# A change to a kernel

A Trainium2 kernel in Tile for eight cores. Each change is traced through the code before it is run; then its result is given, and at the end why.

## The inputs

From the reference program:

~~~python
kernel_name = 'mk_conv_seq_d2_conv_nchw512_r4_beae93'
~~~

The reference program's inputs, by name, type and shape, before any split over the cores:

~~~text
x: bfloat16 [16, 128, 32, 32]
L0_conv_norm_w: bfloat16 [128]
L0_conv_norm_b: bfloat16 [128]
L0_conv_qkv_w: bfloat16 [384, 128]
L0_conv_qkv_b: bfloat16 [384]
L0_conv_proj_w: bfloat16 [128, 128]
L0_conv_proj_b: bfloat16 [128]
L1_conv_norm1_w: bfloat16 [1, 128, 1, 1]
L1_conv_conv_w: bfloat16 [128, 128]
L1_conv_conv_b: bfloat16 [128]
L1_conv_norm2_w: bfloat16 [1, 128, 1, 1]
L1_conv_ffn_w1: bfloat16 [512, 128]
L1_conv_ffn_b1: bfloat16 [512]
L1_conv_ffn_w2: bfloat16 [128, 512]
L1_conv_ffn_b2: bfloat16 [128]
~~~

## The kernel

This version passes the check below.

~~~python
import concourse.bass as bass
import concourse.tile as tile
from concourse import mybir
from concourse.libnrt import (
    PhysicalAddress,
    get_dma_mask_from_physical,
    logical_to_physical_core_id,
)
F32 = mybir.dt.float32
BF16 = mybir.dt.bfloat16
I32 = mybir.dt.int32
ACTF = mybir.ActivationFunctionType
ALU = mybir.AluOpType
ET = mybir.EngineType
C = 128
L = 1024
NIMG = 2
BLOCKS = [(0, 0, 512), (0, 512, 512), (1, 0, 512), (1, 512, 256), (1, 768, 256)]
NB = len(BLOCKS)
LAG = 2
UG = 3
TAIL = [0, 4, 3, 4, 3, 4, 2, 3, 1, 4, 2, 3, 3, 2, 4, 0, 3, 2, 4, 2, 4, 1, 4, 3, 2, 4, 4, 3, 4]
WARM = (0, 6, 8)
SAFE = 82944.0
def input_shard_spec():
    return {"x": (("core_a", "core_b", "hbm"), None, None, None)}
def kernel(tc, ins, outs):
    nc = tc.nc
    ins = {k: v[tuple(slice(None) for _ in v.shape)] for k, v in ins.items()}
    out = outs[0][:, :, :, :]
    out_v = out.rearrange("(r i) c h w -> i c r (h w)", i=NIMG)
    x_v = ins["x"].rearrange("i c h w -> i c (h w)")
    from contextlib import ExitStack
    with ExitStack() as es:
        cst = es.enter_context(tc.tile_pool(name="cst", bufs=1))
        stg = es.enter_context(tc.tile_pool(name="stg", bufs=1))
        ppool = es.enter_context(tc.tile_pool(name="pp", bufs=6))
        wk = es.enter_context(tc.tile_pool(name="wk", bufs=2))
        wl = es.enter_context(tc.tile_pool(name="wl", bufs=1))
        fb = es.enter_context(tc.tile_pool(name="fb", bufs=2))
        ps_s = es.enter_context(
            tc.tile_pool(name="ps_s", bufs=2, space=bass.MemoryType.PSUM)
        )
        ps_m = es.enter_context(
            tc.tile_pool(name="ps_m", bufs=2, space=bass.MemoryType.PSUM)
        )
        def misc(shape=(C, 512), dt=F32):
            return ps_m.tile(list(shape), dt, name="misc", tag="m")
        def stile():
            return ps_s.tile([C, UG * 512], F32, name="sps", tag="s")
        recv = [stg.tile([C, 8, w], BF16, name=f"recv{b}") for b, (_, _, w) in enumerate(BLOCKS)]
        ysb = [stg.tile([C, w], BF16, name=f"ysb{b}") for b, (_, _, w) in enumerate(BLOCKS)]
        cc = es.enter_context(
            tc.collective(
                replica_groups=[list(range(8))],
                shared_outs=[r[:] for r in recv],
                sems=NB,
            )
        )
        ms = tc.manual_schedule(engines={ET.PE, ET.Activation, ET.DVE, ET.Pool})
        es.enter_context(ms)
        xs = [cst.tile([C, L], BF16, name=f"x{i}") for i in range(NIMG)]
        nc.sync.dma_start(out=xs[0][:, 0:512], in_=x_v[0, :, 0:512])
        nc.scalar.dma_start(out=xs[0][:, 512:1024], in_=x_v[0, :, 512:1024])
        qw_nat = cst.tile([C, 3, C], BF16, name="qw_nat")
        nc.sync.dma_start(
            out=qw_nat[:], in_=ins["L0_conv_qkv_w"].rearrange("(t p) c -> p t c", p=C)
        )
        NV = 11
        vecs = cst.tile([NV, C], BF16, name="vecs")
        vec_srcs = [
            ins["L0_conv_norm_w"],
            ins["L0_conv_norm_b"],
            ins["L0_conv_proj_b"],
            ins["L1_conv_conv_b"],
            ins["L1_conv_ffn_b2"],
            ins["L1_conv_norm1_w"].rearrange("a c h w -> (a c h w)"),
            ins["L1_conv_norm2_w"].rearrange("a c h w -> (a c h w)"),
        ]
        qb_row = cst.tile([1, 3 * C], BF16, name="qb_row")
        nc.scalar.dma_start(out=vecs[0:1, :], in_=vec_srcs[0][None, :])
        nc.sync.dma_start(out=vecs[1:2, :], in_=vec_srcs[1][None, :])
        nc.scalar.dma_start(out=qb_row[:], in_=ins["L0_conv_qkv_b"][None, :])
        nc.scalar.preload_act_table_set("exp_and_others")
        nc.sync.dma_start(out=xs[1][:], in_=x_v[1])
        for i in range(2, 7):
            nc.sync.dma_start(out=vecs[i : i + 1, :], in_=vec_srcs[i][None, :])
        nc.sync.dma_start(
            out=vecs[7:11, :], in_=ins["L1_conv_ffn_b1"].rearrange("(t c) -> t c", c=C)
        )
        pw_nat = cst.tile([C, C], BF16, name="pw_nat")
        nc.sync.dma_start(out=pw_nat[:], in_=ins["L0_conv_proj_w"])
        cw_nat = cst.tile([C, C], BF16, name="cw_nat")
        nc.sync.dma_start(out=cw_nat[:], in_=ins["L1_conv_conv_w"])
        w1_nat = cst.tile([C, 4, C], BF16, name="w1_nat")
        nc.sync.dma_start(
            out=w1_nat[:], in_=ins["L1_conv_ffn_w1"].rearrange("(t p) c -> p t c", p=C)
        )
        w2_nat = cst.tile([C, 4 * C], BF16, name="w2_nat")
        nc.sync.dma_start(out=w2_nat[:], in_=ins["L1_conv_ffn_w2"])
        ident = cst.tile([C, C], BF16, name="ident")
        identf = cst.tile([C, C], F32, name="identf")
        nc.gpsimd.memset(identf[:], 0.0)
        nc.gpsimd.affine_select(
            out=identf[:], in_=identf[:], compare_op=ALU.not_equal, fill=1.0, base=0,
            pattern=[[-1, C]], channel_multiplier=1,
        )
        neg_half = cst.tile([C, 8], F32, name="neg_half")
        nc.gpsimd.memset(neg_half[:], -0.5)
        vT = [[cst.tile([C, 4, 8, 32], BF16, name=f"vT{i}{h}") for h in range(2)] for i in range(NIMG)]
        pw_pad = cst.tile([C, 8, 32], BF16, name="pw_pad")
        mneg = cst.tile([C, 4, 4, 32], BF16, name="mneg")
        for h in range(2):
            nc.gpsimd.memset(vT[0][h][:, :, :, 16:32], 1.0)
        nc.gpsimd.memset(mneg[:], 0.0)
        nc.gpsimd.memset(pw_pad[:], 0.0)
        ones_b = cst.tile([C, C], BF16, name="ones_b")
        nc.vector.memset(ones_b[:], 1.0)
        junk = cst.tile([C, 512], BF16, name="junk")
        nc.vector.memset(junk[:], 0.0)
        mean_col = cst.tile([C, 1], BF16, name="mean_col")
        nc.vector.memset(mean_col[:], 1.0 / C)
        wqT = cst.tile([C, 8, 32], BF16, name="wqT")
        wkT = cst.tile([C, 8, 32], BF16, name="wkT")
        wvT = cst.tile([C, 8, 16], BF16, name="wvT")
        nc.vector.memset(wqT[:], 0.0)
        nc.vector.memset(wkT[:], 0.0)
        brow = cst.tile([1, 3, 8, 32], BF16, name="brow")
        nc.vector.memset(brow[:], 0.0)
        nc.vector.memset(brow[:, 1, :, 16:17], 1.0)
        nc.vector.tensor_copy(ident[:], identf[:])
        gsum = cst.tile([C, 32], F32, name="gsum")
        nc.vector.tensor_reduce(
            out=gsum[:], in_=identf[:].rearrange("p (g k) -> p g k", k=4),
            axis=mybir.AxisListType.X, op=ALU.add,
        )
        gmat = cst.tile([C, 32, 4], F32, name="gmat")
        nc.vector.tensor_scalar(
            out=gmat[:], in0=gsum[:, :, None].to_broadcast([C, 32, 4]),
            scalar1=0.25, scalar2=None, op0=ALU.mult,
        )
        hid = [[cst.tile([C, 512], BF16, name=f"hid{i}{h}") for h in range(2)] for i in range(NIMG)]
        qT = [
            [[cst.tile([C, 512], BF16, name=f"q{i}{g}{h}") for h in range(2)] for g in range(2)]
            for i in range(NIMG)
        ]
        kT = [
            [[cst.tile([C, 512], BF16, name=f"k{i}{g}{h}") for h in range(2)] for g in range(2)]
            for i in range(NIMG)
        ]
        vcol = cst.tile([C, NV], F32, name="vcol")
        bcol = cst.tile([C, 6], F32, name="bcol")
        bvb = cst.tile([C, 2], BF16, name="bvb")
        pbias = cst.tile([C, 1], F32, name="pbias")
        pwT = cst.tile([C, 2, C], BF16, name="pwT")
        cwT = cst.tile([C, C], BF16, name="cwT")
        w1T = cst.tile([C, 4 * C], BF16, name="w1T")
        w2T = cst.tile([C, 4, C], BF16, name="w2T")
        dsel = cst.tile([C, 4], BF16, name="dsel")
        hsel = cst.tile([C, 4], BF16, name="hsel")
        hselh = cst.tile([C, 4], F32, name="hselh")
        NW, NBB, PB, CB, B2, N1W, N2W, B1 = range(8)
        gnt = {}
        def gn_stats(i, h):
            if h == 0:
                gnt[i] = cst.tile([C, 2, 6], F32, name=f"bnst{i}")
            nc.vector.bn_stats(
                out=gnt[i][:, h, :], in_=xs[i][:, 512 * h : 512 * h + 512]
            )
        def gn_mm(i):
            st = gnt[i]
            mv = wk.tile([C, 2], F32, name="mv", tag="mv")
            nc.vector.bn_aggr(out=mv[:], in_=st[:].rearrange("p a b -> p (a b)"))
            st2 = wk.tile([C, 2], F32, name="st2", tag="st2")
            nc.vector.tensor_copy(st2[:, 0:1], mv[:, 0:1])
            nc.vector.scalar_tensor_tensor(
                out=st2[:, 1:2], in0=mv[:, 0:1], scalar=mv[:, 0:1], in1=mv[:, 1:2],
                op0=ALU.mult, op1=ALU.add,
            )
            gnt[i] = st2
        def gn_mm2(i):
            st2 = gnt[i]
            gps = misc((C, 2))
            nc.tensor.matmul(
                gps[:], lhsT=gmat[:].rearrange("p g k -> p (g k)"), rhs=st2[:],
                start=True, stop=True,
            )
            gm = wk.tile([C, 4], F32, name="gm", tag="gm")
            nc.vector.tensor_copy(gm[:, 0:2], gps[:])
            nc.vector.scalar_tensor_tensor(
                out=gm[:, 2:3], in0=gm[:, 0:1], scalar=gm[:, 0:1], in1=gm[:, 1:2],
                op0=ALU.mult, op1=ALU.subtract,
            )
            nc.vector.tensor_scalar(
                out=gm[:, 2:3], in0=gm[:, 2:3], scalar1=-1.0, scalar2=1e-5,
                op0=ALU.mult, op1=ALU.add,
            )
            rs = wk.tile([C, 3], F32, name="rs", tag="rs")
            nc.gpsimd.tensor_tensor(
                out=rs[:, 0:1], in0=gm[:, 2:3], in1=neg_half[:, 0:1], op=ALU.pow
            )
            gnt[i] = (gm, rs)
        def gn_scale(i):
            gm, rs = gnt[i]
            nc.vector.tensor_tensor(
                out=rs[:, 1:2], in0=rs[:, 0:1], in1=vcol[:, NW : NW + 1], op=ALU.mult
            )
            nc.vector.scalar_tensor_tensor(
                out=rs[:, 2:3], in0=gm[:, 0:1], scalar=rs[:, 1:2],
                in1=vcol[:, NBB : NBB + 1], op0=ALU.mult, op1=ALU.subtract,
            )
            for h in range(2):
                nc.vector.tensor_scalar(
                    out=hid[i][h][:],
                    in0=xs[i][:, 512 * h : 512 * h + 512],
                    scalar1=rs[:, 1:2], scalar2=rs[:, 2:3],
                    op0=ALU.mult, op1=ALU.subtract,
                )
        def qk_mm(dst_ps, i, s, g, h):
            w = (wqT, wkT)[s]
            nc.tensor.matmul(
                dst_ps,
                lhsT=w[:, 4 * g : 4 * g + 4, :].rearrange("c h k -> c (h k)"),
                rhs=hid[i][h][:], start=True, stop=True,
            )
        def qk_evac(src_ps, i, s, g, h, act=False):
            dst = (qT, kT)[s][i][g][h][:]
            bias = bcol[:, 2 * s + g : 2 * s + g + 1]
            if act:
                nc.scalar.activation(out=dst, in_=src_ps, func=ACTF.Identity, bias=bias)
            else:
                nc.vector.tensor_scalar(
                    out=dst, in0=src_ps, scalar1=bias, scalar2=None, op0=ALU.add,
                )
        def warm_up(sp, cols):
            nc.tensor.matmul(
                sp[:, 0:cols], lhsT=ones_b[:], rhs=junk[:, 0:cols],
                start=True, stop=True,
            )
        wt = stile()
        for r in range(22):
            warm_up(wt, 128)
        gn_stats(0, 0)
        gn_stats(0, 1)
        gn_mm(0)
        gn_mm2(0)
        for r in range(WARM[0]):
            warm_up(wt, 128)
        tp = misc((C, 3, C), BF16)
        for t in range(3):
            nc.tensor.transpose(tp[:, t, :], qw_nat[:, t, :], ident[:])
        tpv = tp[:].rearrange("c t (a) -> c (t a)").rearrange("c (h k) -> c h k", k=48)
        sa = misc((C, 256))
        vps = sa[:, 0:16].bitcast(BF16)
        nc.tensor.transpose(vps[:, 0:2], vecs[0:2, :], ident[0:2, 0:2])
        nc.vector.tensor_copy(wqT[:, :, 0:16], tpv[:, :, 0:16])
        nc.vector.tensor_copy(vcol[:, 0:2], vps[:, 0:2])
        qbv = qb_row[:].rearrange("p (h s k) -> p s h k", s=3, k=16)
        nc.vector.tensor_copy(brow[:, :, :, 0:16], qbv)
        nc.vector.tensor_copy(wkT[:, :, 0:16], tpv[:, :, 16:32])
        for s in range(3):
            for g in range(2):
                nc.tensor.matmul(
                    sa[:, 128 + 2 * s + g : 128 + 2 * s + g + 1],
                    lhsT=brow[:, s, 4 * g : 4 * g + 4, :].rearrange("p h k -> p (h k)"),
                    rhs=ones_b[0:1, 0:1],
                    start=True, stop=True,
                )
        for r in range(WARM[1]):
            warm_up(wt, 128)
        gn_scale(0)
        nc.vector.tensor_copy(bcol[:], sa[:, 128:134])
        nc.vector.tensor_copy(wvT[:], tpv[:, :, 32:48])
        sb = stile()
        sc = misc()
        qk_mm(sb[:, 0:512], 0, 0, 0, 0)
        qk_mm(sc[:], 0, 1, 0, 0)
        for r in range(WARM[2]):
            warm_up(wt, 128)
        qk_evac(sb[:, 0:512], 0, 0, 0, 0)
        qk_evac(sc[:], 0, 1, 0, 0, act=True)
        nc.vector.tensor_reduce(
            out=hselh[:], in_=identf[:].rearrange("p (j k) -> p j k", k=32),
            axis=mybir.AxisListType.X, op=ALU.add,
        )
        nc.vector.tensor_copy(hsel[:], hselh[:])
        nc.vector.tensor_copy(
            dsel[:], identf[:].rearrange("p (j k) -> p j k", k=32)[:, :, 16]
        )
        def f_qk(i, s, g, h):
            ps = misc()
            qk_mm(ps[:], i, s, g, h)
            qk_evac(ps[:], i, s, g, h)
        def f_v(i, half):
            ps = misc()
            for t in range(4):
                nc.tensor.matmul(
                    ps[:, 128 * t : 128 * t + 128],
                    lhsT=hid[i][half][:, 128 * t : 128 * t + 128],
                    rhs=wvT[:].rearrange("c h k -> c (h k)"),
                    start=True, stop=True,
                )
            nc.vector.tensor_copy(
                vT[i][half][:, :, :, 0:16],
                ps[:].rearrange("p (s h k) -> p s h k", s=4, h=8),
            )
        flag = [cst.tile([1, 1], I32, name=f"flag{i}") for i in range(NIMG)]
        nmx = [cst.tile([C, 2, 2, 2], F32, name=f"nmx{i}") for i in range(NIMG)]
        sqt = {}
        def f_square(i, s, g, h):
            src = (qT, kT)[s][i][g][h]
            t = wk.tile([C, 512], BF16, name="sq", tag=f"sq{s}{g}{h}", bufs=1)
            nc.vector.tensor_tensor(out=t[:], in0=src[:], in1=src[:], op=ALU.mult)
            sqt[(i, s, g, h)] = t
        def f_norm(i, parts):
            ps = misc((C, len(parts), 4, 4))
            for n_, (s, g, h) in enumerate(parts):
                for t in range(4):
                    nc.tensor.matmul(
                        ps[:, n_, t, :], lhsT=sqt[(i, s, g, h)][:, 128 * t : 128 * t + 128],
                        rhs=hsel[:], start=True, stop=True,
                    )
            for n_, (s, g, h) in enumerate(parts):
                nc.vector.tensor_reduce(
                    out=nmx[i][:, s, g, h : h + 1],
                    in_=ps[:, n_].rearrange("p t k -> p (t k)"),
                    axis=mybir.AxisListType.X, op=ALU.max,
                )
        def f_flag1(parts):
            mc = wk.tile([C, 2], BF16, name="mc", tag="mc")
            for s, ap in enumerate(parts):
                nc.vector.tensor_reduce(
                    out=mc[:, s : s + 1], in_=ap, axis=mybir.AxisListType.X, op=ALU.max
                )
            return mc
        def f_flag2(fl, mc):
            ps = misc((1, 2, C))
            for s in range(2):
                nc.tensor.matmul(
                    ps[:, s, :], lhsT=mc[:, s : s + 1], rhs=ident[:],
                    start=True, stop=True,
                )
            m2 = wk.tile([1, 4], F32, name="m2", tag="m2")
            nc.vector.tensor_reduce(
                out=m2[:, 0:2], in_=ps[:], axis=mybir.AxisListType.X, op=ALU.max,
            )
            nc.vector.tensor_tensor(
                out=m2[:, 2:3], in0=m2[:, 0:1], in1=m2[:, 1:2], op=ALU.mult
            )
            nc.vector.tensor_scalar(
                out=fl[:], in0=m2[:, 2:3], scalar1=SAFE, scalar2=None, op0=ALU.is_le,
            )
        def all_norms(i):
            return [nmx[i][:, s].rearrange("p g h -> p (g h)") for s in range(2)]
        def gen_pro0():
            f_v(0, 0)
            yield 0
            f_qk(0, 1, 0, 1)
            yield 1
            f_qk(0, 0, 1, 0)
            f_square(0, 0, 0, 0)
            f_square(0, 1, 0, 0)
            yield 1
            f_qk(0, 1, 1, 0)
            f_square(0, 1, 0, 1)
            f_square(0, 0, 1, 0)
            yield 1
            f_norm(0, [(0, 0, 0), (1, 0, 0), (1, 0, 1)])
            f_qk(0, 1, 1, 1)
            f_square(0, 1, 1, 0)
            yield 1
            f_norm(0, [(0, 1, 0), (1, 1, 0)])
            f_qk(0, 0, 0, 1)
            f_square(0, 1, 1, 1)
            yield 1
            f_v(0, 1)
            f_square(0, 0, 0, 1)
            yield 1
            f_norm(0, [(1, 1, 1), (0, 0, 1)])
            f_qk(0, 0, 1, 1)
            f_square(0, 0, 1, 1)
            yield 1
            f_norm(0, [(0, 1, 1)])
            mc = f_flag1(all_norms(0))
            yield 0
            f_flag2(flag[0], mc)
        def gen_w():
            vp = misc((C, 16), BF16)
            nc.tensor.transpose(vp[:, 0:NV], vecs[0:NV, :], ident[0:NV, 0:NV])
            nc.vector.tensor_copy(vcol[:, 2:NV], vp[:, 2:NV])
            nc.vector.tensor_copy(
                pw_pad[:, :, 0:16], pw_nat[:].rearrange("o (h k) -> o h k", k=16)
            )
            yield 1
            pp = misc((C, 2, C), BF16)
            for g in range(2):
                nc.tensor.transpose(
                    pp[:, g, :],
                    pw_pad[:, 4 * g : 4 * g + 4, :].rearrange("o h k -> o (h k)"),
                    ident[:],
                )
            nc.vector.tensor_copy(pwT[:], pp[:])
            nc.vector.tensor_copy(bvb[:], bcol[:, 4:6])
            yield 2
            pb = misc((C, 1))
            for g in range(2):
                nc.tensor.matmul(
                    pb[:], lhsT=pwT[:, g, :], rhs=bvb[:, g : g + 1],
                    start=(g == 0), stop=(g == 1),
                )
            nc.vector.tensor_tensor(
                out=pbias[:], in0=pb[:], in1=vcol[:, PB : PB + 1], op=ALU.add
            )
            yield 1
            cp = misc((C, C), BF16)
            nc.tensor.transpose(cp[:], cw_nat[:], ident[:])
            nc.vector.tensor_copy(cwT[:], cp[:])
            yield 1
            wp = misc((C, 4, C), BF16)
            for t in range(4):
                nc.tensor.transpose(wp[:, t, :], w1_nat[:, t, :], ident[:])
            nc.vector.tensor_scalar(
                out=w1T[:], in0=wp[:].rearrange("c t h -> c (t h)"),
                scalar1=vcol[:, N2W : N2W + 1], scalar2=None, op0=ALU.mult,
            )
            yield 1
            wp2 = misc((C, 4, C), BF16)
            for t in range(4):
                nc.tensor.transpose(wp2[:, t, :], w2_nat[:, C * t : C * t + C], ident[:])
            nc.vector.tensor_copy(w2T[:], wp2[:])
            yield 1
        def gen_img1():
            for h in range(2):
                nc.gpsimd.memset(vT[1][h][:, :, :, 16:32], 1.0)
            gn_stats(1, 0)
            gn_stats(1, 1)
            yield 1
            gn_mm(1)
            yield 1
            gn_mm2(1)
            yield 2
            gn_scale(1)
            yield 2
            for g in range(2):
                for s in range(2):
                    for h in range(2):
                        f_qk(1, s, g, h)
                        yield 1
                        f_square(1, s, g, h)
                f_v(1, g)
                yield 2
                f_norm(1, [(0, g, 0), (0, g, 1)])
                yield 1
                f_norm(1, [(1, g, 0), (1, g, 1)])
                yield 1
            mc = f_flag1(all_norms(1))
            yield 1
            f_flag2(flag[1], mc)
        def put_max(i, parts):
            for g, hf in parts:
                mxs = fb.tile([C, 4, 4], F32, name="mxs", tag="mxs")
                for j in range(4):
                    rows = slice(32 * j, 32 * j + 32)
                    for tt in range(4):
                        sp = stile()
                        for h in range(2):
                            nc.tensor.matmul(
                                sp[:, 512 * h : 512 * h + 512],
                                lhsT=qT[i][g][hf][rows, 128 * tt : 128 * tt + 128],
                                rhs=kT[i][g][h][rows, :],
                                start=True, stop=True,
                            )
                        nc.vector.tensor_reduce(
                            out=mxs[:, tt, j : j + 1], in_=sp[:, 0:1024],
                            axis=mybir.AxisListType.X, op=ALU.max,
                        )
                nc.vector.tensor_scalar(
                    out=mneg[:, :, :, 16], in0=mxs[:], scalar1=-1.0, scalar2=None,
                    op0=ALU.mult,
                )
                sp = stile()
                for tt in range(4):
                    nc.tensor.matmul(
                        sp[:, 128 * tt : 128 * tt + 128],
                        lhsT=mneg[:, tt].rearrange("p h k -> p (h k)"),
                        rhs=ident[:], start=True, stop=True,
                    )
                qs = qT[i][g][hf][:]
                nc.vector.tensor_tensor(out=qs, in0=sp[:, 0:512], in1=qs, op=ALU.add)
        def unless_safe(fl, engines):
            safe = nc.values_load(
                fl[:], engines=engines, min_val=0, max_val=1,
                skip_runtime_bounds_check_because="result of a comparison",
            )
            return tc.If(safe == 0, preferred_fallthrough_block=False)
        an_t = {}
        def gen_norm(b, g, pv):
            w = BLOCKS[b][2]
            nt = w // C
            pvs = wk.tile([C, 512], BF16, name="pvs", tag="pvs")
            nc.vector.tensor_copy(pvs[:, 0:w], pv[:, 0:w])
            yield 1
            dps = misc((C, 4, 4))
            for t in range(nt):
                nc.tensor.matmul(
                    dps[:, t, :], lhsT=pvs[:, C * t : C * t + C], rhs=dsel[:],
                    start=True, stop=True,
                )
            rt = wk.tile([C, 4, 4], F32, name="rt", tag="rt")
            nc.vector.reciprocal(rt[:, 0:nt], dps[:, 0:nt])
            rx = wk.tile([C, 4, 4, 32], BF16, name="rx", tag="rx")
            nc.gpsimd.tensor_copy(
                rx[:, 0:nt], rt[:, 0:nt, :, None].to_broadcast([C, nt, 4, 32])
            )
            yield 2
            rb = misc()
            for t in range(nt):
                nc.tensor.matmul(
                    rb[:, C * t : C * t + C],
                    lhsT=rx[:, t].rearrange("p j k -> p (j k)"),
                    rhs=ident[:], start=True, stop=True,
                )
            an = wk.tile([C, 512], BF16, name=f"an{g}", tag=f"an{g}")
            nc.vector.tensor_tensor(
                out=an[:, 0:w], in0=pvs[:, 0:w], in1=rb[:, 0:w], op=ALU.mult
            )
            an_t[(b, g)] = an
            yield 2
        def rms(b, src, nm, wcol=None):
            w = BLOCKS[b][2]
            nt = w // C
            sq = wk.tile([C, 512], BF16, name="rsq", tag="rsq")
            nc.vector.tensor_tensor(out=sq[:, 0:w], in0=src[:], in1=src[:], op=ALU.mult)
            yield 2
            mp = misc((C, 4))
            for t in range(nt):
                nc.tensor.matmul(
                    mp[:, t : t + 1], lhsT=sq[:, C * t : C * t + C], rhs=mean_col[:],
                    start=True, stop=True,
                )
            me = wk.tile([C, 4], F32, name="me", tag="me")
            nc.vector.tensor_scalar(
                out=me[:, 0:nt], in0=mp[:, 0:nt], scalar1=1e-8, scalar2=None, op0=ALU.add
            )
            rr = wk.tile([C, 4], BF16, name="rr", tag="rr")
            nc.gpsimd.tensor_tensor(
                out=rr[:, 0:nt], in0=me[:, 0:nt], in1=neg_half[:, 0:nt], op=ALU.pow
            )
            yield 3
            rb = misc()
            for t in range(nt):
                nc.tensor.matmul(
                    rb[:, C * t : C * t + C],
                    lhsT=rr[:, t : t + 1].to_broadcast([C, C]),
                    rhs=ident[:], start=True, stop=True,
                )
            xn = wl.tile([C, w], BF16, name=f"xn{nm}{b}")
            if wcol is None:
                nc.vector.tensor_tensor(out=xn[:], in0=src[:], in1=rb[:, 0:w], op=ALU.mult)
            else:
                nc.vector.scalar_tensor_tensor(
                    out=xn[:], in0=src[:], scalar=wcol, in1=rb[:, 0:w],
                    op0=ALU.mult, op1=ALU.mult,
                )
            rms_out[(b, nm)] = xn
        rms_out = {}
        def gen_l1(b):
            i, t0, w = BLOCKS[b]
            pp = misc()
            for g in range(2):
                nc.tensor.matmul(
                    pp[:, 0:w], lhsT=pwT[:, g, :], rhs=an_t[(b, g)][:, 0:w],
                    start=(g == 0), stop=(g == 1),
                )
            x1 = wl.tile([C, w], F32, name=f"x1{b}")
            nc.vector.scalar_tensor_tensor(
                out=x1[:], in0=pp[:, 0:w], scalar=pbias[:], in1=xs[i][:, t0 : t0 + w],
                op0=ALU.add, op1=ALU.add,
            )
            yield from rms(b, x1, "a", vcol[:, N1W : N1W + 1])
            yield "gate"
            h1 = wl.tile([C, w], BF16, name=f"h1{b}")
            nc.scalar.activation(out=h1[:], in_=rms_out[(b, "a")][:], func=ACTF.Gelu)
            yield 1
            cp = misc()
            nc.tensor.matmul(cp[:, 0:w], lhsT=cwT[:], rhs=h1[:], start=True, stop=True)
            x2 = wl.tile([C, w], F32, name=f"x2{b}")
            nc.vector.scalar_tensor_tensor(
                out=x2[:], in0=cp[:, 0:w], scalar=vcol[:, CB : CB + 1], in1=x1[:],
                op0=ALU.add, op1=ALU.add,
            )
            yield from rms(b, x2, "b")
            yield "gate"
            xn2 = rms_out[(b, "b")]
            h2 = wl.tile([C, 4, w], BF16, name=f"h2{b}")
            per = UG * 512 // w
            for t0_ in range(0, 4, per):
                n = min(per, 4 - t0_)
                fp = stile()
                for t in range(n):
                    o = fp[:, w * t : w * t + w]
                    nc.tensor.matmul(
                        o, lhsT=w1T[:, C * (t0_ + t) : C * (t0_ + t) + C], rhs=xn2[:],
                        start=True, stop=True,
                    )
                for t in range(n):
                    nc.scalar.activation(
                        out=h2[:, t0_ + t, :], in_=fp[:, w * t : w * t + w],
                        func=ACTF.Gelu, bias=vcol[:, B1 + t0_ + t : B1 + t0_ + t + 1],
                    )
            yield 2
            yp = misc()
            for t in range(4):
                nc.tensor.matmul(
                    yp[:, 0:w], lhsT=w2T[:, t, :], rhs=h2[:, t, :],
                    start=(t == 0), stop=(t == 3),
                )
            nc.vector.scalar_tensor_tensor(
                out=ysb[b][:], in0=yp[:, 0:w], scalar=vcol[:, B2 : B2 + 1], in1=x2[:],
                op0=ALU.add, op1=ALU.add,
            )
            send(b)
        def send(b):
            i, t0, w = BLOCKS[b]
            cols = slice(t0, t0 + w)
            for arm in tc.SwitchCoreId([ET.Pool, ET.SP]):
                rank = arm.logical % 8
                base = arm.logical - rank
                phys = [
                    logical_to_physical_core_id(base + r, arm.node_id_4)
                    for r in range(8)
                ]
                me = arm.pa.phys
                if rank == 0:
                    cc.wait_entry_barrier(synchronizes=[recv[b][:]])
                    nc.sync.dma_start(out=out_v[i, :, 0, cols], in_=ysb[b][:])
                    total = sum(
                        get_dma_mask_from_physical(phys[r], me).bit_count()
                        for r in range(1, 8)
                    )
                    cc.wait_inc(cc.sems[b], total, acquire=[recv[b][:]])
                    nc.sync.dma_start(
                        out=out_v[i, :, 1:8, cols], in_=recv[b][:, 1:8, :]
                    )
                else:
                    pa = PhysicalAddress.from_phys(phys[0], node_id=arm.node_id_4)
                    cc.remote_dma(
                        recv[b][:, rank, :], ysb[b][:],
                        remote_sem=cc.sems[b], pid=pa.pnc, routing_id=pa.rid,
                        dma_engine_mask=get_dma_mask_from_physical(me, phys[0]),
                    )
        units = [
            (b, g, sg, j)
            for b in range(NB) for g in range(2)
            for sg in range(8 * BLOCKS[b][2] // 512) for j in range(4)
        ]
        groups = [units[n : n + UG] for n in range(0, len(units), UG)]
        NS = len(groups)
        ptiles = {}
        pvt = {}
        last_step = {}
        for n, grp in enumerate(groups):
            for u in grp:
                last_step[u[0]] = n
        def emit_s(n, pt=None, warm=0):
            sp = stile()
            if warm:
                warm_up(sp, warm)
            for u, (b, g, sg, j) in enumerate(groups[n]):
                i, t0, w = BLOCKS[b]
                for k in range(512 // w):
                    st = sg * (512 // w) + k
                    nc.tensor.matmul(
                        sp[:, 512 * u + w * k : 512 * u + w * k + w],
                        lhsT=kT[i][g][st // 4][
                            32 * j : 32 * j + 32, 128 * (st % 4) : 128 * (st % 4) + 128
                        ],
                        rhs=qT[i][g][t0 // 512][32 * j : 32 * j + 32, t0 % 512 : t0 % 512 + w],
                        start=True, stop=True,
                    )
            if pt is None:
                pt = ppool.tile([C, UG * 512], BF16, name="pt", tag="pt")
            w = 512 * len(groups[n])
            nc.scalar.activation(
                out=pt[:, 0:w], in_=sp[:, 0:w], func=ACTF.Exp, scale=0.25
            )
            return pt
        def emit_pv(n, pt):
            for u, (b, g, sg, j) in enumerate(groups[n]):
                i, t0, w = BLOCKS[b]
                if (b, g) not in pvt:
                    pvt[(b, g)] = misc()
                pv = pvt[(b, g)]
                for k in range(512 // w):
                    st = sg * (512 // w) + k
                    nc.tensor.matmul(
                        pv[32 * j : 32 * j + 32, 0:w],
                        lhsT=vT[i][st // 4][:, st % 4, 4 * g + j, :],
                        rhs=pt[:, 512 * u + w * k : 512 * u + w * k + w],
                        start=(st == 0), stop=(st == 7),
                        skip_group_check=True,
                    )
                    if (st, j) == (7, 3):
                        post.append((b, g, pv))
        post = []
        fill = {}
        gated = {}
        def add(name, gen, n, prio):
            fill[name] = [gen, n, prio]
        def run(name, n):
            f = fill[name]
            r = next(f[0], "end")
            if r == "end":
                del fill[name]
            elif r == "gate":
                gated[name] = fill.pop(name)
            else:
                f[1] = n + r
            return r
        def open_gate(name, n):
            f = gated.pop(name)
            f[1] = n
            f[2] = 30 + name
            fill[name] = f
        def chain(b, g, pv):
            yield from gen_norm(b, g, pv)
            if g == 1:
                yield from gen_l1(b)
        def do_post(n):
            while post:
                b, g, pv = post.pop(0)
                name = b if g == 1 else (b, 0)
                add(name, chain(b, g, pv), n, -1)
                run(name, n)
                if g == 1:
                    fill[name][2] = 5 + b
        def fillers(n, k):
            for _ in range(k):
                ready = [(f[2], f[1], nm) for nm, f in fill.items() if f[1] <= n]
                if not ready:
                    return
                nm = min(ready, key=lambda r: r[0:2])[2]
                run(nm, n)
        G1 = 40
        MID = 62
        add("pro0", gen_pro0(), 0, -2)
        for n in range(NS):
            ptiles[n] = emit_s(n, warm=512 if n > 0 else 0)
            if n >= LAG:
                emit_pv(n - LAG, ptiles.pop(n - LAG))
            if n == 8:
                with unless_safe(flag[0], [ET.PE, ET.DVE, ET.Activation]):
                    put_max(0, [(0, 0)])
                    for r in range(n + 1):
                        if r in ptiles:
                            emit_s(r, ptiles[r])
                        else:
                            pt = fb.tile([C, UG * 512], BF16, name="rpt", tag="rpt")
                            emit_s(r, pt)
                            emit_pv(r, pt)
            if n == 9:
                with unless_safe(flag[0], [ET.PE, ET.DVE]):
                    put_max(0, [(1, 0)])
            if n == 15:
                with unless_safe(flag[0], [ET.PE, ET.DVE]):
                    put_max(0, [(0, 1), (1, 1)])
            if n == G1:
                assert "i1" not in fill, "i1"
                with unless_safe(flag[1], [ET.PE, ET.DVE]):
                    put_max(1, [(0, 0), (0, 1)])
            if n == G1 + 5:
                with unless_safe(flag[1], [ET.PE, ET.DVE]):
                    put_max(1, [(1, 0), (1, 1)])
            nb = len(post)
            do_post(n)
            if not nb:
                fillers(n, 2 if n in (0, 7) else 1)
            if n == 8:
                add("w", gen_w(), n, 0)
            if n == 8:
                add("i1", gen_img1(), n, -0.5)
            if n == MID:
                for nm in sorted(gated):
                    open_gate(nm, n)
                    run(nm, n)
        for n in range(NS - LAG, NS):
            emit_pv(n, ptiles.pop(n))
        do_post(NS)
        for nm in [z for z in fill if isinstance(z, tuple)]:
            while nm in fill:
                run(nm, NS)
        for b in TAIL:
            if b in gated:
                open_gate(b, NS)
            run(b, NS)
        assert not fill and not gated, (list(fill), list(gated))
~~~

## The check

Each version is built for the chip and then run in the instruction-level simulator with its race detector on. The run must end, and the outputs must be finite and agree with the reference within bounds. A version can fail by a data race, a semaphore race, a deadlock, NaN or inf, wrong values, a read of memory that it has not written, or a refusal by the build. The simulator fills memory that was never written with NaN and refuses most reads of bytes that still belong to an earlier tile. Tile gives a tile its slot at its first write; tiles of one tag take their slots in the order in which the code first writes them, while other ready work may be reordered; a deadlock over slots is found when the kernel is built. The race detector takes semaphore waits and drains, with what follows from them, as order. Queue order serves between TensorE's matmuls and transposes, except in the row-tile case below; on another engine it does not order a compute instruction's write after an earlier compute instruction's read, whatever the distance. It also counts as data races, when nothing orders them, two engines on one PSUM bank and 32-partition quadrant, reads included; two matmuls from different row tiles of one tiling mode into one bank and quadrant; and two Pool instructions in which different Q7 cores both read or both write the same 16 partitions, the cores being counted from each operand's start partition. A wait on an engine's compute instruction covers its earlier compute instructions. Most reads of SBUF or PSUM bytes last written under another tensor's name are refused, padding included.

## Change 1, to the kernel above

~~~diff
--- before.py
+++ after.py
@@ -21,6 +21,7 @@
 UG = 3
 TAIL = [0, 4, 3, 4, 3, 4, 2, 3, 1, 4, 2, 3, 3, 2, 4, 0, 3, 2, 4, 2, 4, 1, 4, 3, 2, 4, 4, 3, 4]
 WARM = (0, 6, 8)
+WARM_COLS = {False: 512, True: 256}
 SAFE = 82944.0
 def input_shard_spec():
     return {"x": (("core_a", "core_b", "hbm"), None, None, None)}
@@ -305,33 +306,28 @@
                 ps[:].rearrange("p (s h k) -> p s h k", s=4, h=8),
             )
         flag = [cst.tile([1, 1], I32, name=f"flag{i}") for i in range(NIMG)]
-        nmx = [cst.tile([C, 2, 2, 2], F32, name=f"nmx{i}") for i in range(NIMG)]
         sqt = {}
         def f_square(i, s, g, h):
             src = (qT, kT)[s][i][g][h]
             t = wk.tile([C, 512], BF16, name="sq", tag=f"sq{s}{g}{h}", bufs=1)
             nc.vector.tensor_tensor(out=t[:], in0=src[:], in1=src[:], op=ALU.mult)
             sqt[(i, s, g, h)] = t
-        def f_norm(i, parts):
-            ps = misc((C, len(parts), 4, 4))
-            for n_, (s, g, h) in enumerate(parts):
-                for t in range(4):
-                    nc.tensor.matmul(
-                        ps[:, n_, t, :], lhsT=sqt[(i, s, g, h)][:, 128 * t : 128 * t + 128],
-                        rhs=hsel[:], start=True, stop=True,
-                    )
-            for n_, (s, g, h) in enumerate(parts):
-                nc.vector.tensor_reduce(
-                    out=nmx[i][:, s, g, h : h + 1],
-                    in_=ps[:, n_].rearrange("p t k -> p (t k)"),
-                    axis=mybir.AxisListType.X, op=ALU.max,
-                )
-        def f_flag1(parts):
+        def f_norm(i):
+            ps = misc((C, 2, 2, 2, 4, 4))
+            for s in range(2):
+                for g in range(2):
+                    for h in range(2):
+                        for t in range(4):
+                            nc.tensor.matmul(
+                                ps[:, s, g, h, t, :],
+                                lhsT=sqt[(i, s, g, h)][:, 128 * t : 128 * t + 128],
+                                rhs=hsel[:], start=True, stop=True,
+                            )
             mc = wk.tile([C, 2], BF16, name="mc", tag="mc")
-            for s, ap in enumerate(parts):
-                nc.vector.tensor_reduce(
-                    out=mc[:, s : s + 1], in_=ap, axis=mybir.AxisListType.X, op=ALU.max
-                )
+            nc.vector.tensor_reduce(
+                out=mc[:], in_=ps[:].rearrange("p s g h t k -> p s (g h t k)"),
+                axis=mybir.AxisListType.X, op=ALU.max,
+            )
             return mc
         def f_flag2(fl, mc):
             ps = misc((1, 2, C))
@@ -350,8 +346,6 @@
             nc.vector.tensor_scalar(
                 out=fl[:], in0=m2[:, 2:3], scalar1=SAFE, scalar2=None, op0=ALU.is_le,
             )
-        def all_norms(i):
-            return [nmx[i][:, s].rearrange("p g h -> p (g h)") for s in range(2)]
         def gen_pro0():
             f_v(0, 0)
             yield 0
@@ -365,24 +359,20 @@
             f_square(0, 1, 0, 1)
             f_square(0, 0, 1, 0)
             yield 1
-            f_norm(0, [(0, 0, 0), (1, 0, 0), (1, 0, 1)])
             f_qk(0, 1, 1, 1)
             f_square(0, 1, 1, 0)
             yield 1
-            f_norm(0, [(0, 1, 0), (1, 1, 0)])
             f_qk(0, 0, 0, 1)
             f_square(0, 1, 1, 1)
             yield 1
             f_v(0, 1)
             f_square(0, 0, 0, 1)
             yield 1
-            f_norm(0, [(1, 1, 1), (0, 0, 1)])
             f_qk(0, 0, 1, 1)
             f_square(0, 0, 1, 1)
             yield 1
-            f_norm(0, [(0, 1, 1)])
-            mc = f_flag1(all_norms(0))
-            yield 0
+            mc = f_norm(0)
+            yield 1
             f_flag2(flag[0], mc)
         def gen_w():
             vp = misc((C, 16), BF16)
@@ -448,37 +438,36 @@
                         yield 1
                         f_square(1, s, g, h)
                 f_v(1, g)
-                yield 2
-                f_norm(1, [(0, g, 0), (0, g, 1)])
                 yield 1
-                f_norm(1, [(1, g, 0), (1, g, 1)])
-                yield 1
-            mc = f_flag1(all_norms(1))
-            yield 1
+            yield 1
+            mc = f_norm(1)
+            yield 2
             f_flag2(flag[1], mc)
         def put_max(i, parts):
             for g, hf in parts:
-                mxs = fb.tile([C, 4, 4], F32, name="mxs", tag="mxs")
+                mxs = fb.tile([C, 4, 4, 2], F32, name="mxs", tag="mxs")
                 for j in range(4):
                     rows = slice(32 * j, 32 * j + 32)
                     for tt in range(4):
-                        sp = stile()
                         for h in range(2):
+                            sp = misc()
                             nc.tensor.matmul(
-                                sp[:, 512 * h : 512 * h + 512],
-                                lhsT=qT[i][g][hf][rows, 128 * tt : 128 * tt + 128],
-                                rhs=kT[i][g][h][rows, :],
-                                start=True, stop=True,
+                                sp[:], lhsT=qT[i][g][hf][rows, 128 * tt : 128 * tt + 128],
+                                rhs=kT[i][g][h][rows, :], start=True, stop=True,
                             )
-                        nc.vector.tensor_reduce(
-                            out=mxs[:, tt, j : j + 1], in_=sp[:, 0:1024],
-                            axis=mybir.AxisListType.X, op=ALU.max,
-                        )
+                            nc.vector.tensor_reduce(
+                                out=mxs[:, tt, j, h : h + 1], in_=sp[:],
+                                axis=mybir.AxisListType.X, op=ALU.max,
+                            )
+                nc.vector.tensor_reduce(
+                    out=mneg[:, :, :, 16], in_=mxs[:], axis=mybir.AxisListType.X,
+                    op=ALU.max,
+                )
                 nc.vector.tensor_scalar(
-                    out=mneg[:, :, :, 16], in0=mxs[:], scalar1=-1.0, scalar2=None,
-                    op0=ALU.mult,
-                )
-                sp = stile()
+                    out=mneg[:, :, :, 16], in0=mneg[:, :, :, 16], scalar1=-1.0,
+                    scalar2=None, op0=ALU.mult,
+                )
+                sp = misc()
                 for tt in range(4):
                     nc.tensor.matmul(
                         sp[:, 128 * tt : 128 * tt + 128],
@@ -486,7 +475,7 @@
                         rhs=ident[:], start=True, stop=True,
                     )
                 qs = qT[i][g][hf][:]
-                nc.vector.tensor_tensor(out=qs, in0=sp[:, 0:512], in1=qs, op=ALU.add)
+                nc.vector.tensor_tensor(out=qs, in0=sp[:], in1=qs, op=ALU.add)
         def unless_safe(fl, engines):
             safe = nc.values_load(
                 fl[:], engines=engines, min_val=0, max_val=1,
@@ -654,7 +643,8 @@
             for b in range(NB) for g in range(2)
             for sg in range(8 * BLOCKS[b][2] // 512) for j in range(4)
         ]
-        groups = [units[n : n + UG] for n in range(0, len(units), UG)]
+        cuts = list(range(0, 32, UG)) + list(range(32, len(units) + UG, UG))
+        groups = [units[a:z] for a, z in zip(cuts[:-1], cuts[1:])]
         NS = len(groups)
         ptiles = {}
         pvt = {}
@@ -662,29 +652,36 @@
         for n, grp in enumerate(groups):
             for u in grp:
                 last_step[u[0]] = n
-        def emit_s(n, pt=None, warm=0):
+        def s_unit(dst, unit):
+            b, g, sg, j = unit
+            i, t0, w = BLOCKS[b]
+            for k in range(512 // w):
+                st = sg * (512 // w) + k
+                nc.tensor.matmul(
+                    dst[:, w * k : w * k + w],
+                    lhsT=kT[i][g][st // 4][
+                        32 * j : 32 * j + 32, 128 * (st % 4) : 128 * (st % 4) + 128
+                    ],
+                    rhs=qT[i][g][t0 // 512][32 * j : 32 * j + 32, t0 % 512 : t0 % 512 + w],
+                    start=True, stop=True,
+                )
+        def exp_act(dst, src):
+            nc.scalar.activation(out=dst, in_=src, func=ACTF.Exp, scale=0.25)
+        def emit_s(n, warm=0):
             sp = stile()
             if warm:
                 warm_up(sp, warm)
-            for u, (b, g, sg, j) in enumerate(groups[n]):
-                i, t0, w = BLOCKS[b]
-                for k in range(512 // w):
-                    st = sg * (512 // w) + k
-                    nc.tensor.matmul(
-                        sp[:, 512 * u + w * k : 512 * u + w * k + w],
-                        lhsT=kT[i][g][st // 4][
-                            32 * j : 32 * j + 32, 128 * (st % 4) : 128 * (st % 4) + 128
-                        ],
-                        rhs=qT[i][g][t0 // 512][32 * j : 32 * j + 32, t0 % 512 : t0 % 512 + w],
-                        start=True, stop=True,
-                    )
-            if pt is None:
-                pt = ppool.tile([C, UG * 512], BF16, name="pt", tag="pt")
+            for u, unit in enumerate(groups[n]):
+                s_unit(sp[:, 512 * u : 512 * u + 512], unit)
+            pt = ppool.tile([C, UG * 512], BF16, name="pt", tag="pt")
             w = 512 * len(groups[n])
-            nc.scalar.activation(
-                out=pt[:, 0:w], in_=sp[:, 0:w], func=ACTF.Exp, scale=0.25
-            )
+            exp_act(pt[:, 0:w], sp[:, 0:w])
             return pt
+        def redo_s(n, pt):
+            for u, unit in enumerate(groups[n]):
+                sp = misc()
+                s_unit(sp, unit)
+                exp_act(pt[:, 512 * u : 512 * u + 512], sp[:])
         def emit_pv(n, pt):
             for u, (b, g, sg, j) in enumerate(groups[n]):
                 i, t0, w = BLOCKS[b]
@@ -710,6 +707,7 @@
         def run(name, n):
             f = fill[name]
             r = next(f[0], "end")
+            print('LOG', n, name, r)
             if r == "end":
                 del fill[name]
             elif r == "gate":
@@ -735,33 +733,38 @@
                 if g == 1:
                     fill[name][2] = 5 + b
         def fillers(n, k):
+            big = False
             for _ in range(k):
                 ready = [(f[2], f[1], nm) for nm, f in fill.items() if f[1] <= n]
                 if not ready:
-                    return
+                    break
                 nm = min(ready, key=lambda r: r[0:2])[2]
+                big = big or nm in ("pro0", "i1") or isinstance(nm, int)
                 run(nm, n)
+            return big
         G1 = 40
         MID = 62
         add("pro0", gen_pro0(), 0, -2)
+        heavy = False
         for n in range(NS):
-            ptiles[n] = emit_s(n, warm=512 if n > 0 else 0)
+            ptiles[n] = emit_s(n, warm=WARM_COLS[heavy] if n > 0 else 0)
+            heavy = False
             if n >= LAG:
                 emit_pv(n - LAG, ptiles.pop(n - LAG))
-            if n == 8:
+            if n == 9:
                 with unless_safe(flag[0], [ET.PE, ET.DVE, ET.Activation]):
                     put_max(0, [(0, 0)])
                     for r in range(n + 1):
                         if r in ptiles:
-                            emit_s(r, ptiles[r])
+                            redo_s(r, ptiles[r])
                         else:
                             pt = fb.tile([C, UG * 512], BF16, name="rpt", tag="rpt")
-                            emit_s(r, pt)
+                            redo_s(r, pt)
                             emit_pv(r, pt)
-            if n == 9:
+            if n == 10:
                 with unless_safe(flag[0], [ET.PE, ET.DVE]):
                     put_max(0, [(1, 0)])
-            if n == 15:
+            if n == 16:
                 with unless_safe(flag[0], [ET.PE, ET.DVE]):
                     put_max(0, [(0, 1), (1, 1)])
             if n == G1:
@@ -774,10 +777,10 @@
             nb = len(post)
             do_post(n)
             if not nb:
-                fillers(n, 2 if n in (0, 7) else 1)
-            if n == 8:
+                heavy = fillers(n, 2 if n == 0 else 1)
+            if n == 9:
                 add("w", gen_w(), n, 0)
-            if n == 8:
+            if n == 7:
                 add("i1", gen_img1(), n, -0.5)
             if n == MID:
                 for nm in sorted(gated):
~~~

### Trace

1. The diff in order.
 - `WARM_COLS` is added.
 - `nmx`, `f_flag1` and `all_norms` go. `f_norm(i)` writes all eight norm parts into one `misc` tile and reduces it into `mc`.
 - `gen_pro0` and `gen_img1` have fewer or different yields.
 - `put_max` takes tag "m" instead of "s", `mxs` becomes `[C,4,4,2]`, and a reduce into `mneg` is followed by an in-place negate.
 - `groups` is cut at unit 32.
 - `emit_s` is split into `s_unit`, `exp_act` and `redo_s`, the last on tag "m".
 - `run` prints. `fillers` returns a bool that sets the warm-up width.
 - The `If` blocks move from 8, 9, 15 to 9, 10, 16. "w" is added at 9 and "i1" at 7.

2. Cuts. Units: 3 blocks x 64 + 2 x 32 = 256. The first range gives 0,3,...,30 (11 entries). The second gives 32,35,...,257 (76 entries). That is 87 cuts and 86 groups. Group 9 holds units 27-29, group 10 holds 30 and 31, group 11 starts at 32, and group 85 holds 254 and 255. No unit is lost or doubled, and NS stays 86. Group 10 has exp width 1024, and both banks are written.

3. `f_norm`: 2·2·2·4·4 fp32 = 512 B, inside one bank. All matmuls have K=128 and disjoint columns with `start=True`, and nothing accumulates across them, so clearing bits does no harm (the Trainium skill's PSUM page: `first_mm` clears bits, not data). The reduce gives `[C,2]`, matching `mc`. Are all eight squares of image 0 written by then? pro0 runs twice at n=0, then once at each of n=1..8. Squares come at n=1 (two), 2 (two), 3, 4, 5, 6: eight. The norm is at n=7 and the flag at n=8. The `If` at n=9 comes after that.

4. Square tags have `bufs=1`. Does image 1 reuse a slot too early? "i1" is added at n=7, but pro0 wins at n=8 with priority -2. The first `f_square(1,...)` is at n=18, long after the norm at n=7. Closed.

5. Is q changed at the right moment? At n=9 `ptiles` holds {8,9}, since `emit_pv(7)` popped 7. The redo covers r=0..9, units 0-29, all b0 g0; r=0..7 also redo PV, with st=0 restarting each column quadrant. Group 10 is emitted afterwards with the adjusted q. g=1 is adjusted at n=10 and first used by group 11, which is what the cut provides. Half 1 is adjusted at n=16; unit 64 is in group 21. Image 1 is adjusted at 40 and 45; units 128 and 160 are in groups 43 and 53. All are in time.

6. Slots of tag "m" (2 bufs). Inside the `If` at n=9, pv(0,0) holds one and the flag tile of n=8 has been reduced. Each `redo_s` or `put_max` tile is written, read and released before the next, so one slot is enough. At n=10, 16, 40 and 45 only one pv is live: at 45 pv(1,1) was copied out at n=44, leaving pv(2,0). Group 21 (units 62-64) opens pv(1,0) while pv(0,1) is live: two slots, and the copy in `do_post(23)` frees one. No cycle over slots.

7. Row tiles in one bank? `put_max` goes from j to j+1 in the same physical slot. The new tile waits for the DVE reduce of the old one, which waited for its matmul, so the two row tiles are ordered by a semaphore chain. In `redo_s` the ACT exp plays that part. Within `s_unit` both k use the same j. In `emit_s` each unit has its own bank. Warm-up with 256 columns is K=128, and the unit later writes all 512 columns, so exp reads written bytes.

8. `put_max` operands: every `mxs[:, tt, j, h]` is written, 32 elements. The reduce over X gives `[C,4,4]` into bf16 SBUF. The negate runs in place with identical access patterns, and negating after rounding gives the same value. The PSUM input of the last add is its only PSUM operand. The engines given to each `If` cover PE and DVE, plus Activation where exp is redone.

9. `run(b, NS)` raises KeyError on a finished block, and the final assert wants none left. `TAIL` is unchanged while the timing moved. Do the counts still match? `TAIL` has 0:2, 1:2, 2:6, 3:8, 4:11. A g=1 chain takes 12 runs with gates at 6 and 10. Posts fall at n = 12, 23, 34, 44, 55, 66, 71, 76, 82, then NS.

10. Hand run.
 - i1: 9, 10, 11, 14, 16, 18-22, 24-29, 31 (flag). It is gone before 40.
 - (0,0): 12, 13, 15, 17. w: 30, 32, 36, 38, 40, 41, 42. (1,0): 34, 35, 37, 39.
 - b0: 23, 33, 43, 45, 47, 50 gate. b1: 44, 46, 48, 51, 53, 57 gate. (2,0): 55, 56, 58, 60.
 - n=62 opens both. b0: 62, 63, 65, 68 gate. b1: 62, 64, 70, 80 gate.
 - b2: 66, 67, 69, 73, 75, 78 gate. (3,0): 71, 72, 74, 77.
 - b3: 76, 79, 81, 84. (4,0): 82, 83, 85 and one after the loop. b4: one at `do_post(NS)`.
 Left: b0 12-10=2, b1 2, b2 6, b3 8, b4 11. Exactly `TAIL`.

11. Do later w runs leave a reader ahead of its writer? `pwT` and `pbias` are written at 32 and 36; `pwT` is read at 36 by the matmuls that form `pbias`, and `gen_l1` first reads both at 45. `cwT`, `w1T` and `w2T` are read only after 62. `vcol` columns 0 and 1, used by `gn_scale(1)`, predate the loop.

12. Does the stretched b0 chain starve a 2-slot tag? `pvs` of (0,1) lives from 23 to 43, with (1,0) from 34 to 37, and the next is at 44: free. `rx` of (0,1) lives 33-43, of (1,0) 35-37, next at 46. `rr` of b1 lives 70-80 and of b2 75-78, next in the tail. `an0` holds (0,0) and (1,0); (2,0) comes at 58, after the read at 45. `rsq` of b0 and b1 are read at 65 and 70, next at 73. No cycle.

13. `heavy` is always a bool, so the dictionary lookup holds; `print` emits nothing to the chip.

14. The riskiest points are the fixed `TAIL` counts, closed by step 10, and tag "m" inside the `If`, closed by the release after each reduce or exp while one pv is live. No fault was found, so the forecast is that the version passes.

Verdict before the run: it passes the check (chance of passing: 88 in 100).

### Result

The version deadlocked.

~~~text
concourse.bass_interp.DeadlockException: Deadlock detected!
Tile misc_749 (needed by I-747, BassTileConditionalBlock from kernel.py::765) is waiting for a slot of tag 'm' of pool 'ps_m' (bufs=2); only 1 of that tag's slots is held (by misc_350), but this control-flow block can't start until as many are free as its body uses.
If the tiles on a line above must be live at the same time, raise bufs= for their tag or give some of them another tag.
Core 0, ins I-854, InstBNStatsAggregate from kernel.py::174 deadlocked waiting for instruction I-747, BassTileConditionalBlock from kernel.py::765 to start in instruction I-854
Core 0, ins I-856, InstTensorCopy from kernel.py::176 deadlocked waiting for instruction I-854, InstBNStatsAggregate from kernel.py::174 to complete in instruction I-856
Core 0, ins I-857, InstTensorScalarPtr from kernel.py::177 deadlocked waiting for instruction I-854, InstBNStatsAggregate from kernel.py::174 to complete in instruction I-857
Core 0, ins I-857, InstTensorScalarPtr from kernel.py::177 deadlocked waiting for instruction I-856, InstTensorCopy from kernel.py::176 to start in instruction I-857
Core 0, ins I-859, InstMatmult from kernel.py::237 deadlocked waiting for instruction I-747, BassTileConditionalBlock from kernel.py::765 to start in instruction I-859
Core 0, ins I-860, InstMatmult from kernel.py::660 deadlocked waiting for instruction I-852, InstTensorTensor from kernel.py::478 to complete in instruction I-860
Core 0, ins I-860, InstMatmult from kernel.py::660 deadlocked waiting for instruction I-859, InstMatmult from kernel.py::237 to start in instruction I-860
Core 0, ins I-861, InstMatmult from kernel.py::660 deadlocked waiting for instruction I-852, InstTensorTensor from kernel.py::478 to complete in instruction I-861
Core 0, ins I-861, InstMatmult from kernel.py::660 deadlocked waiting for instruction I-860, InstMatmult from kernel.py::660 to start in instruction I-861
Core 0, ins I-861, InstMatmult from kernel.py::660 deadloc
~~~

## Trying a fix

The message is cut, but its line 765 is complete: the `If` at n = 10, holding `put_max(0, [(1, 0)])`, cannot start. The change moved `put_max` from `stile()` to `misc()`. Its consecutive h tiles can take both slots of tag "m", and the block needs its body's count free before it starts. misc_350 holds one; it is likely pv(0,0), opened at n = 2 and finished by group 10's PV at n = 12, behind the block. The blocks at 16, 40 and 45 also meet a live pv, and `redo_s` at 9 draws on "m" too. The bodies can take a tag with no holder across the block. Tag "s" fits: each `emit_s` tile ends at its exp. More "m" slots would not: 2·3 + 2 banks fill PSUM.

~~~diff
--- before.py
+++ after.py
@@ -451,11 +451,11 @@
                     for tt in range(4):
                         for h in range(2):
-                            sp = misc()
+                            sp = stile()
                             nc.tensor.matmul(
-                                sp[:], lhsT=qT[i][g][hf][rows, 128 * tt : 128 * tt + 128],
+                                sp[:, 0:512], lhsT=qT[i][g][hf][rows, 128 * tt : 128 * tt + 128],
                                 rhs=kT[i][g][h][rows, :], start=True, stop=True,
                             )
                             nc.vector.tensor_reduce(
-                                out=mxs[:, tt, j, h : h + 1], in_=sp[:],
+                                out=mxs[:, tt, j, h : h + 1], in_=sp[:, 0:512],
                                 axis=mybir.AxisListType.X, op=ALU.max,
                             )
@@ -468,5 +468,5 @@
                     scalar2=None, op0=ALU.mult,
                 )
-                sp = misc()
+                sp = stile()
                 for tt in range(4):
                     nc.tensor.matmul(
@@ -476,5 +476,5 @@
                     )
                 qs = qT[i][g][hf][:]
-                nc.vector.tensor_tensor(out=qs, in0=sp[:], in1=qs, op=ALU.add)
+                nc.vector.tensor_tensor(out=qs, in0=sp[:, 0:512], in1=qs, op=ALU.add)
         def unless_safe(fl, engines):
             safe = nc.values_load(
@@ -680,7 +680,7 @@
         def redo_s(n, pt):
             for u, unit in enumerate(groups[n]):
-                sp = misc()
+                sp = stile()
                 s_unit(sp, unit)
-                exp_act(pt[:, 512 * u : 512 * u + 512], sp[:])
+                exp_act(pt[:, 512 * u : 512 * u + 512], sp[:, 0:512])
         def emit_pv(n, pt):
             for u, (b, g, sg, j) in enumerate(groups[n]):
~~~

No block body allocates from "m" any more, so a live pv cannot hold one up. Both "s" slots become free once the earlier exps finish, and none of those exps waits for the block. Every read stays in columns 0:512, which the matmuls write, and PSUM stays at eight banks. Slot reuse still waits for the reduce or exp, which orders row tiles. The remaining risk is a later fault that the build stop hid, such as the moved filler schedule. Chance of passing: 87 in 100.

The patched version passed the check.

The pass confirms that the blocks start once `put_max` and `redo_s` draw from tag "s"; it does not identify misc_350 or show that the `redo_s` hunk was needed, and the patched version was not run on a chip. The patch cures the fault for the check. It gives up the change's move of these tiles to tag "m" and keeps the other parts, with the split maxima and the per-unit redo.

## Why change 1 failed

The deciding rule comes from the message: a control-flow block whose body uses no tile of the tag from outside can't start until as many of that tag's slots are free as its body uses, up to `bufs`. Under this kernel's `manual_schedule`, TensorE work placed after the block waits for it, so a tile whose last reader lies behind the block cannot free its slot first. Before the change `stile()` protected these lines: no tile of tag "s" is held across a block.

On a chip. The build stops while the instructions are being ordered, so no program exists and nothing reaches a chip.

The trace in hindsight. Step 6 went wrong: "Each `redo_s` or `put_max` tile is written, read and released before the next, so one slot is enough." It assumed that a slot freed inside an `If` body can be counted again there, as in straight-line code. The printed code showed `bufs=2` and more than one `misc()` per body. Step 6 even counted the live pv, then compared it with one slot instead of two. Step 14 repeated the claim.

Why the larger block at n = 9, which also draws several `misc()` tiles but itself uses pv(0,0), is not reported is settled by neither the message nor the run. The `TAIL` count of step 10 stands: the patched version leaves `TAIL` and the schedule alone and passes.

To carry over. When tiles inside a `tc.If` body move to another tag, and the body uses no tile of that tag from outside, count the slots the body draws from that tag, up to `bufs`, and require that many free at its start beside every tile of the tag still live across the block. Do not rely on release inside the body to lower that count.
